# A change to a kernel

A Trainium2 kernel in raw Bass. Each change is traced through the code before it is run; then its result is given, and at the end why.

## The inputs

From the reference program:

~~~python
kernel_name = 'mk_gnn_ffn_d2_gnn_r16_ad7b88'
~~~

The reference program's inputs, by name, type and shape:

~~~text
x: float32 [6250, 256]
src: int32 [100000]
dst: int32 [100000]
edge_weight: float32 [100000]
L0_gnn_W: float32 [256, 256]
L0_gnn_bias: float32 [256]
L0_gnn_gamma: float32 [256]
L0_gnn_beta: float32 [256]
L0_ffn_attention_mask: float32 [8, 1, 1, 256]
L0_ffn_wr: float32 [256, 1]
L0_ffn_br: float32 [1]
L0_ffn_w1: float32 [256, 1024]
L0_ffn_b1: float32 [1024]
L0_ffn_w2: float32 [1024, 256]
L0_ffn_b2: float32 [256]
L1_gnn_W1: float32 [256, 256]
L1_gnn_b1: float32 [256]
L1_gnn_W2: float32 [256, 256]
L1_gnn_b2: float32 [256]
L1_gnn_eps: float32 [1]
L1_gnn_offset: float32 [256]
L1_gnn_scale: float32 [256]
L1_ffn_Wr: float32 [256, 8]
L1_ffn_br: float32 [8]
L1_ffn_ln_g: float32 [8, 256]
L1_ffn_ln_b: float32 [8, 256]
L1_ffn_W1: float32 [8, 256, 1024]
L1_ffn_b1: float32 [8, 1024]
L1_ffn_W2: float32 [8, 1024, 256]
L1_ffn_b2: float32 [8, 256]
~~~

## The kernel

This version passes the check below. Parts that the changes do not touch are left out, as marked.

~~~python
from contextlib import ExitStack, contextmanager
import concourse.bass as bass
from concourse import mybir
ALU = mybir.AluOpType
ACT = mybir.ActivationFunctionType
AX = mybir.AxisListType
F32 = mybir.dt.float32
I32 = mybir.dt.int32
U32 = mybir.dt.uint32
F32R = mybir.dt.float32r
P = 128
D = 256
KD = D // P
N = 6250
NT = -(-N // P)
NLAST = N - (NT - 1) * P
E = 100000
EJ = -(-E // P)
ETAIL = E - (P - 1) * EJ
NB = NT + 1
SORT_J = 23
SORT_STEPS = EJ // SORT_J
PER = 3
CHUNKS = -(-((E + NT * (P - 1)) // P + 1) // 32) * 32
REC = 4
GB = 16
GSEM = 4
STEPS = CHUNKS // GB
BANK = 512
GROUP = 7
GROUPS = NT // GROUP
TOPK = max(1, int(0.5 * N)) - 1
NE = 8
HM = 1024
MT = 2 * P
# ... lines 36 to 43 left out
    def __init__(self, engine, sem):
        self.engine, self.sem, self.base, self.n = engine, sem, 0, 0
# ... lines 46 to 57 left out
def wait(engine, sem, value):
    if not (isinstance(value, int) and value <= 0):
        engine.wait_ge(sem, value)
def build(nc, x, src, dst, edge_weight, g0_w, g0_bias, g0_gamma, g0_beta, f0_wr, f0_br, f0_w1, f0_b1, f0_w2, f0_b2,
          g1_w1, g1_b1, g1_w2, g1_b2, g1_eps, g1_offset, g1_scale, m_wr, m_br, m_g, m_b, m_w1, m_b1, m_w2, m_b2, out):
    dram = lambda name, shape, dt=F32: nc.dram_tensor(name, shape, dt, kind="Internal").ap()
    table = [dram("table0", (NT * P, D)), dram("table1", (NT * P, D))]
# ... lines 65 to 71 left out
    with ctx:
        def sem(name):
            return ctx.enter_context(nc.semaphore(name))
        def sb(name, shape, dt=F32, at=None):
            return (at or ctx).enter_context(nc.sbuf_tensor(name, shape, dt))
        s = Steps(nc.vector, sem("vector_step"))
        dma_open = sem("indirect_dma_open")
        psum = ctx.enter_context(nc.psum_tensor("psum", [P, 8, BANK], F32))
        X = sb("X", [P, NT + 1, D])
        ident = sb("ident", [P, P])
        columns = sb("columns", [P, P])
        before = sb("before", [P, P])
        ones = sb("ones", [P, P])
# ... lines 85 to 87 left out
        stats = sb("stats", [P, NT, 6])
# ... lines 89 to 102 left out
        def row(of, t):
            return of[:, bass.ds(t, 1), :].rearrange("p a d -> p (a d)")
        def group_rows(of, g):
            return of[:, bass.ts(g, GROUP), :]
        def each_group(body):
            for g in range(GROUPS):
                body(g, g, g > 0)
        def over_groups(engine, body):
            body(0, 0, False)
            body(1, 1, False)
            with engine.Fori(1, GROUPS // 2) as i:
                body(2 * i, 0, True)
                body(2 * i + 1, 1, True)
            body(GROUPS - 1, 0, True)
        def row_stats(dve, steps, rows):
            with steps.loop(0, GROUPS, 1) as g:
                for m in range(GROUP):
                    ins = dve.bn_stats(row(stats, g * GROUP + m), row(rows, g * GROUP + m))
                steps(ins)
            row_moments(dve, steps)
        def row_moments(dve, steps):
            mean, var = moments[:, :, 0], moments[:, :, 1]
            steps(dve.tensor_tensor(mean, stats[:, :, 1], stats[:, :, 4], ALU.add))
            steps(dve.tensor_scalar(mean, mean, 0.5, None, ALU.mult))
            steps(dve.tensor_tensor(rstd[:], stats[:, :, 1], stats[:, :, 4], ALU.subtract))
            steps(dve.scalar_tensor_tensor(rstd[:], rstd[:], 0.25, rstd[:], ALU.mult, ALU.mult))
            steps(dve.tensor_tensor(var, stats[:, :, 2], stats[:, :, 5], ALU.add))
            steps(dve.scalar_tensor_tensor(var, var, 1.0 / D, rstd[:], ALU.mult, ALU.add))
# ... lines 131 to 141 left out
        with ExitStack() as scope, nc.Block() as block:
# ... lines 143 to 150 left out
            count = here("count", [P, NB])
# ... lines 152 to 175 left out
            xt = here("xt", [P, PER, KD, P])
# ... lines 177 to 184 left out
            counted = sem("counted")
# ... lines 186 to 195 left out
            turned, turned_out = sem("h_turned"), sem("h_turned_out")
            made, made_out = sem("h_made"), sem("h_made_out")
            stored = [sem(f"h_stored{u}") for u in range(PER)]
            @block.sync
            def _(sp):
# ... lines 201 to 230 left out
            def _(pool):
# ... lines 232 to 248 left out
            def _(dve):
# ... lines 250 to 320 left out
            def _(act):
                def fill(k, u, reused):
                    if reused is not None:
                        act.wait_ge(scattered[u], reused)
                    at = bass.ts(k, SORT_J)
# ... lines 326 to 353 left out
            def _(pe):
                pe.wait_ge(consts_done, 1)
                pe.wait_ge(counted, NB)
                pe.matmul(psum[:, 0, 0:NB], before[:], count[:], start=True, stop=True).then_inc(totals, 1)
                pe.matmul(psum[:, 1, 0:NB], ones[:], count[:], start=True, stop=True).then_inc(totals, 1)
                pe.wait_ge(w0_loaded, 16)
                def tile(t, u, earlier):
# ... lines 361 to 365 left out
                    ins.then_inc(turned, 1)
                    pe.wait_ge(turned_out, t + 1)
                    if earlier is not None:
                        pe.wait_ge(made_out, earlier)
                    for k in range(KD):
                        ins = pe.matmul(psum[:, 2 + PER + u, 0:D], xt[:, u, k, :], w0[:, k, :], start=k == 0, stop=k == KD - 1)
                    ins.then_inc(made, 1)
                for t in range(PER):
                    tile(t, t, None)
                with pe.Fori(1, NT // PER) as i:
                    for u in range(PER):
                        tile(PER * i + u, u, PER * i + (u + 1 - PER))
# ... lines 378 to 397 stand in the diff
            def load(self, sp):
                sp.dma_start(self.w1[:], g1_w1.rearrange("(k p) n -> p k n", p=P)).then_inc(self.loaded, 16)
                sp.dma_start(self.w2[:], g1_w2.rearrange("(k p) n -> p k n", p=P)).then_inc(self.loaded, 16)
                sp.dma_start(self.b1[:], g1_b1).then_inc(self.loaded, 16)
# ... lines 402 to 428 stand in the diff
            def steps_of(self, dve, k, done):
# ... lines 430 to 446 stand in the diff
                dve.wait_ge(self.root_ready, k + 1)
                done(dve.reciprocal(self.root[:], self.root[:]))
                done(dve.scalar_tensor_tensor(row(X, t), self.centred[:], self.root[:, 0:1], row(X, t), ALU.mult, ALU.add))
            def add_offset(self, dve):
                dve.wait_ge(self.loaded, self.LOADS * 16)
                for g in range(GROUPS):
                    ins = dve.tensor_tensor(group_rows(X, g), group_rows(X, g), self.offset[:].unsqueeze(1).to_broadcast([P, GROUP, D]),
                                            ALU.add)
                s(ins)
        def order_finishes(dve):
            chunk_tile_n = chunk_tile[0:1, 0:CHUNKS].rearrange("a (n g) -> a n g", g=GB)[:, :, 0]
            s(dve.tensor_copy(complete[:], chunk_tile_n))
            s(dve.memset(complete[:, 0:1], 0.0))
            s(dve.memset(finished[:, 0:1], 0.0))
            s(dve.tensor_tensor_scan(finished[:, 1:], ones[0:1, 0:STEPS], complete[:], 0.0, ALU.add, ALU.min))
# ... lines 462 to 473 stand in the diff
                got = here("got", [P, 2, GB, D])
# ... lines 475 to 495 stand in the diff
                    sp.dma_start(rec[:, GB:CHUNKS, :], by_chunk[:, GB:CHUNKS, :]).then_inc(rec_in, 16)
                    if through_mlp:
                        tiles_of.load(sp)
                @block.gpsimd
                def _(pool):
                    for n in range(STEPS):
                        u = n % 2
                        if n < 2:
# ... lines 504 to 510 stand in the diff
                                    got[:, u, j, :], None, rows,
                                    bass.IndirectOffsetOnAxis(ap=rec[:, n * GB + j, 0:1].bitcast(U32), axis=0)
                                ).then_inc(gathered[u][g], 16)
                @block.vector
                def _(dve):
                    def make_routes(n, g):
# ... lines 517 to 522 left out
                        ins.then_inc(routed, 1)
                    def add_sums(n, g):
                        first = n * GB + g * GSEM
                        _, tiles = nc.values_load_multi_w_load_instructions(
                            chunk_tile[0:1, first:first + GSEM], engines=(mybir.EngineType.DVE,), min_val=0, max_val=NT - 1,
                            skip_runtime_bounds_check_because="the map is clamped to the tiles")
                        if n + 1 < STEPS:
# ... lines 530 to 624 stand in the diff
                self.ready, self.turned, self.out = sem(name + "ring_ready"), sem(name + "turned"), sem(name + "turned_out")
            def normalise(self, dve, g, u):
                for m in range(GROUP):
                    ins = normalise_tile(dve, self.ring[:, u, m, :], X, g * GROUP + m)
                ins.then_inc(self.ready, 1)
            def turn(self, pe, g, u, m, again):
                if m == 0:
                    pe.wait_ge(self.ready, g + 1)
                if again:
                    pe.wait_ge(self.out, g * GROUP + (m + 1 - GROUP))
                for k in range(KD):
                    ins = pe.transpose(psum[:, m, k * P:(k + 1) * P], self.ring[:, u, m, k * P:(k + 1) * P], ident[:])
                ins.then_inc(self.turned, 1)
        class TokenWeights:
            def __init__(self, scope):
                here = lambda what, shape, dt=F32: sb("f0_" + what, shape, dt, scope)
                self.ht = here("ht", [P, HB * MT])
                self.w1_hi, self.w1_lo = here("w1_hi", [P, KD * HB * P], F32R), here("w1_lo", [P, KD * HB * P], F32R)
                self.w2, self.w2_hi = here("w2", [P, HB * D]), here("w2_hi", [P, HB * D], F32R)
                self.w2_lo = here("w2_lo", [P, HB * D], F32R)
                self.b1, self.b2, self.b2_hi = here("b1", [P, HB]), here("b2", [1, D]), here("b2_hi", [1, D], F32R)
                self.b2_lo, self.ones_r = here("b2_lo", [1, D], F32R), here("ones_r", [1, P], F32R)
                self.loaded, self.high, self.low = sem("f0_weights"), sem("f0_weights_hi"), sem("f0_weights_lo")
            def load(self, sp):
                sp.dma_start(self.ht[:].rearrange("p (k n) -> p k n", k=KD), f0_w1.rearrange("(k p) n -> p k n", p=P)).then_inc(self.loaded, 16)
                sp.dma_start(self.w2[:].rearrange("p (k n) -> p k n", k=HB), f0_w2.rearrange("(k p) n -> p k n", p=P)).then_inc(self.loaded, 16)
                sp.dma_start(self.b1[:], f0_b1).then_inc(self.loaded, 16)
                sp.dma_start(self.b2[:], f0_b2.rearrange("(a n) -> a n", a=1)).then_inc(self.loaded, 16)
            def split_high(self, act):
                act.wait_ge(self.loaded, 64)
                act.copy(self.w1_hi[:], self.ht[:]).then_inc(self.high, 1)
                act.copy(self.w2_hi[:], self.w2[:]).then_inc(self.high, 1)
                act.copy(self.b2_hi[:], self.b2[:]).then_inc(self.high, 1)
                act.copy(self.ones_r[:], ones[0:1, :]).then_inc(self.high, 1)
            def split_low(self, pool):
                pool.wait_ge(self.high, 4)
                pool.tensor_tensor(self.w1_lo[:], self.ht[:], self.w1_hi[:], ALU.subtract).then_inc(self.low, 1)
                pool.tensor_tensor(self.w2_lo[:], self.w2[:], self.w2_hi[:], ALU.subtract).then_inc(self.low, 1)
                pool.tensor_tensor(self.b2_lo[:], self.b2[:], self.b2_hi[:], ALU.subtract).then_inc(self.low, 1)
        HB = HM // P
        assert f0_w1.shape[1] == HM
        token_scope = ctx.enter_context(ExitStack())
        token = TokenWeights(token_scope)
        with ExitStack() as scope, nc.Block() as block:
            here = lambda what, shape, dt=F32: sb("bn_" + what, shape, dt, scope)
# ... lines 670 to 682 stand in the diff
                for to, of in ((gamma, g0_gamma), (beta, g0_beta), (bias, g0_bias)):
                    sp.dma_start(to[:], of).then_inc(params, 16)
                sp.dma_start(wr[:], f0_wr.partition_broadcast(P)).then_inc(params, 16)
                sp.dma_start(f0_br_row[:], f0_br.partition_broadcast(P)).then_inc(params, 16)
                token.load(sp)
                sp.wait_ge(params, 80)
            @block.scalar
# ... lines 690 to 704 stand in the diff
                        act.wait_ge(turn.turned, g * GROUP + (m + 1))
                        act.copy(AT[:, :, bass.ds((g * GROUP + m) * P, P)], psum[:, m, 0:D].rearrange("p (k n) -> p k n", k=KD)
                                 ).then_inc(turn.out, 1)
                over_groups(act, turn_out)
            @block.gpsimd
            def _(pool):
                token.split_low(pool)
                def residual(g, u, again):
                    pool.wait_ge(turn.ready, g + 1)
                    pool.tensor_tensor(group_rows(X, g), group_rows(X, g), turn.ring[:, u, :, :], ALU.add).then_inc(ring_used, 1)
# ... lines 715 to 730 stand in the diff
            def _(dve):
                for k in range(KD):
                    ins = dve.bn_aggr(node_moments[:, k, :], node_stats[:, k, 0:NT, :].rearrange("p i s -> p (i s)"))
                s(ins)
                dve.wait_ge(params, 80)
                dve.tensor_scalar(root[:], node_moments[:, :, 1], 1e-5, None, ALU.add).then_inc(var_ready, 1)
                s(dve.tensor_tensor(shift[:], node_moments[:, :, 0], bias[:], ALU.add))
                s(dve.tensor_tensor(shift[:], bias[:], shift[:], ALU.subtract))
                dve.wait_ge(root_ready, 2)
# ... lines 740 to 754 stand in the diff
                        dve.wait_ge(turn.turned, g * GROUP - GROUP)
                        dve.wait_ge(ring_used, g - 1)
                    turn.normalise(dve, g, u)
                    dve.wait_ge(turn.ready, g + 1)
                    dve.tensor_tensor(scored[:], turn.ring[:, u, :, :], wr[:].unsqueeze(1).to_broadcast([P, GROUP, D]),
                                      ALU.mult).then_inc(score_step, 1)
                    dve.wait_ge(score_step, 2 * g + 1)
                    dve.tensor_reduce(wgt[:, bass.ts(g, GROUP)], scored[:], AX.X, ALU.add).then_inc(score_step, 1)
# ... lines 763 to 765 left out
        class TopK:
            STEPS = 36
            def __init__(self, scope):
# ... lines 769 to 776 left out
                self.counted, self.counted_all, self.done = sem("topk_counted"), sem("topk_all"), sem("topk_done")
            def product(self, pe, n):
                if not isinstance(n, int) or n < 34:
                    pe.wait_ge(self.counted, n + 1)
# ... lines 781 to 785 left out
            def search(self, dve, s):
# ... lines 787 to 789 left out
                counted, counted_all = self.counted, self.counted_all
# ... lines 791 to 837 left out
        with ExitStack() as scope, nc.Block() as block:
            here = lambda what, shape, dt=F32: sb("f0_" + what, shape, dt, scope)
            ht, w1_hi, w1_lo, w2_hi, w2_lo = token.ht, token.w1_hi, token.w1_lo, token.w2_hi, token.w2_lo
            b1, b2_hi, b2_lo, ones_r = token.b1, token.b2_hi, token.b2_lo, token.ones_r
# ... lines 842 to 845 left out
            hid, hid_out, h_hi, h_split = sem("f0_hid"), sem("f0_hid_out"), sem("f0_h_hi"), sem("f0_h_split")
            made, made_out = sem("f0_made"), sem("f0_made_out")
            QUARTER = HB * MT // 4
# ... lines 849 to 851 left out
            def rounds(engine, start, work):
                def at(n, u):
# ... lines 854 to 871 left out
            def _(pe):
# ... lines 873 to 899 left out
            def _(act):
                def work(n, searching, part):
# ... lines 902 to 905 left out
                    if part(1):
                        m, u = part(1)
                        wait(act, made, 2 * (m - 1))
                        for q in range(4):
                            wait(act, h_split, 4 * (m - 1) + (q + 1))
                            for b in range(q * HB // 4, (q + 1) * HB // 4):
                                act.wait_ge(hid, m * HB + (b + 1))
                                act.activation(ht[:, b * MT:(b + 1) * MT], psum[:, 1 + b % 4, 0:MT], ACT.Gelu_apprx_tanh,
                                               bias=b1[:, b:b + 1]).then_inc(hid_out, 1)
                            of = slice(q * QUARTER, (q + 1) * QUARTER)
# ... lines 916 to 926 left out
            def _(pool):
                def work(n, searching, part):
# ... lines 929 to 933 left out
                    if part(1):
                        m, u = part(1)
                        for q in range(4):
                            of = slice(q * QUARTER, (q + 1) * QUARTER)
# ... lines 938 to 941 left out
            def _(dve):
                topk.search(dve, s)
                with s.loop(0, GROUPS, 2) as g:
                    for m in range(GROUP):
                        t = g * GROUP + m
                        own = row(X, t).rearrange("p (k n) -> p k n", k=KD)
                        dve.wait_ge(made_out, t + 1)
# ... lines 949 to 955 left out
        with ExitStack() as scope, nc.Block() as block:
            eps1 = sb("eps1", [P, 1], at=scope)
            eps_in, eps_ready = sem("t1_eps_in"), sem("t1_eps_ready")
            stored = sem("t1_stored")
            turn = Turn("t1_", scope, GROUPS)
            table_rows = table[1].rearrange("(t p) d -> p t d", p=P)
            @block.sync
            def _(sp):
                sp.dma_start(eps1[:], g1_eps.partition_broadcast(P)).then_inc(eps_in, 16)
                def store(g, u, again):
                    sp.wait_ge(turn.ready, g + 1)
                    sp.dma_start(table_rows[:, bass.ts(g, GROUP), :], turn.ring[:, u, :, :]).then_inc(stored, 16)
                each_group(store)
                sp.wait_ge(stored, 16 * GROUPS)
                sp.wait_ge(eps_in, 16)
            @block.scalar
# ... lines 972 to 994 stand in the diff
            C = 2 * NT
            wr, br = here("wr", [P, KD, NE]), here("br", [P, NE])
            xr = here("xr", [P, GROUP, D])
            root2 = here("root2", [P, NT])
            logit, work, work2 = here("logit", [P, NT, NE]), here("work", [P, NT, NE]), here("work2", [P, NT, NE])
# ... lines 1000 to 1009 left out
            at = here("at", [P, C, NE])
# ... lines 1011 to 1017 left out
            turn = Turn("r_", scope, GROUPS)
# ... lines 1019 to 1026 left out
            def _(sp):
# ... lines 1028 to 1043 left out
            def _(act):
# ... lines 1045 to 1047 left out
                def turn_out(g, u, again):
                    for m in range(GROUP):
                        act.wait_ge(turn.turned, g * GROUP + (m + 1))
                        if again or u:
                            act.wait_ge(scored, g * GROUP + (m + 1 - GROUP))
                        act.copy(xr[:, m, :], psum[:, m, 0:D]).then_inc(turn.out, 1)
# ... lines 1054 to 1060 left out
            def _(pe):
# ... lines 1062 to 1089 left out
            def _(dve):
# ... lines 1091 to 1174 left out
        with ExitStack() as scope, nc.Block() as block:
            here = lambda what, shape, dt=F32: sb("e_" + what, shape, dt, scope)
            w1, w2 = here("w1", [P, KD * HM]), here("w2", [P, HB * D])
            w1_hi, w1_lo = here("w1_hi", [P, 2, KD * HM], F32R), here("w1_lo", [P, 2, KD * HM], F32R)
            w2_hi, w2_lo = here("w2_hi", [P, 2, HB * D], F32R), here("w2_lo", [P, 2, HB * D], F32R)
            gain, shift = here("gain", [P, NE, KD]), here("shift", [P, NE, KD])
            b1, b2 = here("b1", [P, NE, HB]), here("b2", [P, NE, D])
            nodes = here("nodes", [P, 2, 2], I32)
            rows = here("rows", [P, 2, 2, D])
            xt = here("xt", [P, KD * MT])
# ... lines 1185 to 1193 left out
            turned, x_ready = sem("e_turned"), sem("e_x_ready")
            hid, hid_out, h_split = sem("e_hid"), sem("e_hid_out"), sem("e_h_split")
            made, made_out = sem("e_made"), sem("e_made_out")
            stored = [sem("e_stored0"), sem("e_stored1")]
            QUARTER = HB * MT // 4
            def rounds(engine, start, work, loop=None):
                def at(n, u, left):
# ... lines 1201 to 1219 left out
            def _(sp):
# ... lines 1221 to 1237 left out
            def _(pool):
# ... lines 1239 to 1256 left out
            def _(pe):
# ... lines 1258 to 1363 left out
        RING = 2 * GROUP
# ... lines 1365 to 1370 left out
            def _(pool):
                for c in range(2 * NT):
                    if c >= RING:
                        pool.wait_ge(added, c - RING + 1)
                    pool.indirect_dma_start(got[:, c % RING, :], None, slots_out,
                                            bass.IndirectOffsetOnAxis(ap=slot[:, c:c + 1].bitcast(U32), axis=0)
                                            ).then_inc(fetched[c % RING // 2], 16)
            @block.vector
            def _(dve):
                with dve.Fori(0, NT // GROUP) as g:
                    for r in range(RING):
                        own = X[:, bass.ds(g * GROUP + r // 2, 1), :].rearrange("p a d -> p (a d)")
                        if r % 2 == 0:
                            dve.wait_ge(fetched[r // 2], (g + 1) * 32)
                        else:
                            dve.wait_ge(added, g * RING + r)
                        dve.scalar_tensor_tensor(own, got[:, r, :], share[:, bass.ds(g * GROUP + r // 2, 1), r % 2], own,
                                                 ALU.mult, ALU.add).then_inc(added, 1)
            @block.sync
            def _(sp):
                with sp.Fori(0, GROUPS - 1) as g:
                    sp.wait_ge(added, (g + 1) * RING)
                    sp.dma_start(by_node(out)[:, bass.ts(g, GROUP), :], group_rows(X, g)).then_inc(stored, 16)
                sp.wait_ge(added, 2 * NT)
                sp.dma_start(by_node(out)[:, NT - GROUP:NT - 1, :], X[:, NT - GROUP:NT - 1, :]).then_inc(stored, 16)
                sp.dma_start(out[(NT - 1) * P:N, :], X[0:NLAST, NT - 1, :]).then_inc(stored, 16)
                sp.wait_ge(stored, 16 * (GROUPS + 1))
# ... lines 1398 to 1427 left out
~~~

## The check

Each version is built for the chip and then run in the instruction-level simulator with its race detector on. The run must end, and the outputs must be finite and agree with the reference within bounds. A version can fail by a data race, a semaphore race, a deadlock, NaN or inf, wrong values, a read of memory that it has not written, or a refusal by the build. The simulator fills memory that was never written with NaN and refuses most reads of bytes that still belong to an earlier tile.

## Change 1, to the kernel above

~~~diff
--- before.py
+++ after.py
@@ -378,20 +378,49 @@
                 tile(NT - 1, 0, NT - PER)
         graph = ctx.enter_context(ExitStack())
         AT = sb("AT", [P, KD, UNITS * MT], at=graph)
+        A = AT[:].rearrange("p k n -> p (k n)").rearrange("p (t d) -> p t d", d=D)
         node_stats = sb("node_stats", [P, KD, NT + 1, 6], at=graph)
         complete = sb("complete", [1, STEPS], at=graph)
         finished = sb("finished", [1, STEPS + 1], at=graph)
-        finish_tile = sb("finish_tile", [1, STEPS + 3], I32, at=graph)
+        finish_tile = sb("finish_tile", [1, STEPS + 4], I32, at=graph)
+        class FinishedTile:
+            def __init__(self, here, name):
+                self.rows = here("rows", [P, D])
+                self.staged, self.turned = sem(name + "staged"), sem(name + "tile_turned")
+            def stage(self, act, k, t):
+                wait(act, self.turned, k)
+                act.copy(self.rows[:], row(A, t)).then_inc(self.staged, 1)
+            def turn(self, pe, k, bank_free, times):
+                wait(pe, bank_free, times)
+                pe.wait_ge(self.staged, k + 1)
+                for i in range(KD):
+                    ins = pe.transpose(psum[:, 7, i * P:(i + 1) * P], self.rows[:, i * P:(i + 1) * P], ident[:])
+                ins.then_inc(self.turned, 1)
+        class NodeStats:
+            def __init__(self, here):
+                self.tile = FinishedTile(here, "g0_")
+                self.counted = sem("g0_counted")
+            def turn(self, pe, k):
+                self.tile.turn(pe, k, self.counted, k)
+            def count(self, dve, k, t, nodes=P):
+                dve.wait_ge(self.tile.turned, k + 1)
+                for i in range(KD):
+                    ins = dve.bn_stats(node_stats[:, i, bass.ds(t, 1), :].rearrange("p a s -> p (a s)"),
+                                       psum[:, 7, i * P:i * P + nodes])
+                ins.then_inc(self.counted, 1)
         class GraphTiles:
             LOADS = 6
             PER_TILE = 5
             def __init__(self, here):
+                self.tile = FinishedTile(here, "g1_")
                 self.w1, self.w2 = here("w1", [P, KD, D]), here("w2", [P, KD, D])
                 self.b1, self.b2 = here("b1", [P, KD]), here("b2", [1, D])
                 self.offset, self.scale = here("offset", [P, D]), here("scale", [P, D])
-                self.hidden, self.centred = here("hidden", [P, KD, P]), here("centred", [P, D])
-                self.stat, self.mean_var, self.root = here("stat", [P, KD, 6]), here("mean_var", [P, 2]), here("root", [P, 1])
+                self.xt, self.hidden = here("xt", [P, KD, P]), here("hidden", [P, KD, P])
+                self.result, self.centred = here("result", [P, D]), here("centred", [P, D])
+                self.stat, self.mean_var, self.root = here("stat", [P, 6]), here("mean_var", [P, 2]), here("root", [P, 1])
                 self.loaded = sem("g1_params")
+                self.xt_out = sem("g1_xt_out")
                 self.hid, self.hid_out, self.made, self.made_out = (sem("g1_" + w) for w in ("hid", "hid_out", "made", "made_out"))
                 self.var_ready, self.root_ready = sem("g1_var"), sem("g1_root")
                 self.step, self.stat_open = sem("g1_tile_step"), sem("g1_stat_open")
@@ -402,27 +431,32 @@
                 sp.dma_start(self.b2[:], g1_b2.rearrange("(a n) -> a n", a=1)).then_inc(self.loaded, 16)
                 sp.dma_start(self.offset[:], g1_offset.partition_broadcast(P)).then_inc(self.loaded, 16)
                 sp.dma_start(self.scale[:], g1_scale.partition_broadcast(P)).then_inc(self.loaded, 16)
-            def result(self, t):
-                return AT[:, :, bass.ts(t, P)]
-            def first_product(self, pe, k, t):
-                wait(pe, self.made_out, k)
+            def turn(self, pe, k):
+                self.tile.turn(pe, k, self.made_out, k)
+            def keep_turned(self, act, k):
+                act.wait_ge(self.tile.turned, k + 1)
+                act.copy(self.xt[:].rearrange("p k n -> p (k n)"), psum[:, 7, 0:D]).then_inc(self.xt_out, 1)
+            def first_product(self, pe, k):
+                pe.wait_ge(self.xt_out, k + 1)
                 for b in range(KD):
                     for i in range(KD):
-                        ins = pe.matmul(psum[:, 7, b * P:(b + 1) * P], self.w1[:, i, b * P:(b + 1) * P],
-                                        AT[:, i, bass.ts(t, P)], start=i == 0, stop=i == KD - 1)
+                        ins = pe.matmul(psum[:, 7, D + b * P:D + (b + 1) * P], self.w1[:, i, b * P:(b + 1) * P],
+                                        self.xt[:, i, :], start=i == 0, stop=i == KD - 1)
                 ins.then_inc(self.hid, 1)
+            def hide(self, act, k):
+                act.wait_ge(self.hid, k + 1)
+                for b in range(KD):
+                    act.activation(self.hidden[:, b, :], psum[:, 7, D + b * P:D + (b + 1) * P], ACT.Relu,
+                                   bias=self.b1[:, b:b + 1]).then_inc(self.hid_out, 1)
             def second_product(self, pe, k):
                 pe.wait_ge(self.hid_out, KD * k + KD)
                 for b in range(KD):
-                    pe.matmul(psum[:, 7, D:2 * D], self.hidden[:, b, :], self.w2[:, b, :], start=b == 0, stop=False)
-                pe.matmul(psum[:, 7, D:2 * D], ones[0:1, :], self.b2[:], start=False, stop=True).then_inc(self.made, 1)
-            def functions(self, act, k, t):
-                act.wait_ge(self.hid, k + 1)
-                for b in range(KD):
-                    act.activation(self.hidden[:, b, :], psum[:, 7, b * P:(b + 1) * P], ACT.Relu,
-                                   bias=self.b1[:, b:b + 1]).then_inc(self.hid_out, 1)
+                    pe.matmul(psum[:, 7, 0:D], self.hidden[:, b, :], self.w2[:, b, :], start=b == 0, stop=False)
+                pe.matmul(psum[:, 7, 0:D], ones[0:1, :], self.b2[:], start=False, stop=True).then_inc(self.made, 1)
+            def keep_result(self, act, k):
+                wait(act, self.step, k * self.PER_TILE - 2)
                 act.wait_ge(self.made, k + 1)
-                act.activation(self.result(t), psum[:, 7, D:2 * D].rearrange("p (k n) -> p k n", k=KD), ACT.Relu).then_inc(self.made_out, 1)
+                act.activation(self.result[:], psum[:, 7, 0:D], ACT.Relu).then_inc(self.made_out, 1)
             def root_of(self, act, k):
                 act.wait_ge(self.var_ready, k + 1)
                 act.activation(self.root[:], self.root[:], ACT.Sqrt).then_inc(self.root_ready, 1)
@@ -430,17 +464,14 @@
                 steps = Steps(dve, self.step)
                 steps.base = k * self.PER_TILE + done
                 return steps
-            def centre(self, dve, k, t):
+            def centre(self, dve, k):
                 done = self.steps_of(dve, k, 0)
-                halves = lambda a: a.rearrange("p (k n) -> p k n", k=KD)
                 dve.wait_ge(self.made_out, k + 1)
-                for i in range(KD):
-                    ins = dve.bn_stats(self.stat[:, i, :], AT[:, i, bass.ts(t, P)])
-                done(ins)
+                done(dve.bn_stats(self.stat[:], self.result[:]))
                 dve.sem_inc(self.stat_open, 1)
-                done(dve.bn_aggr(self.mean_var[:], self.stat[:].rearrange("p k s -> p (k s)")))
+                done(dve.bn_aggr(self.mean_var[:], self.stat[:]))
                 dve.tensor_scalar(self.root[:], self.mean_var[:, 1:2], 1e-10, None, ALU.add).then_inc(self.var_ready, 1)
-                done(dve.scalar_tensor_tensor(halves(self.centred[:]), self.result(t), self.mean_var[:, 0:1], halves(self.scale[:]),
+                done(dve.scalar_tensor_tensor(self.centred[:], self.result[:], self.mean_var[:, 0:1], self.scale[:],
                                               ALU.subtract, ALU.mult))
             def add(self, dve, k, t):
                 done = self.steps_of(dve, k, 3)
@@ -462,12 +493,15 @@
             s(dve.tensor_tensor(complete[:], finished[:, 1:], finished[:, 0:STEPS], ALU.subtract))
             s(dve.scalar_tensor_tensor(complete[:], finished[:, 0:STEPS], -float(NT), complete[:], ALU.add, ALU.mult))
             s(dve.tensor_scalar(finish_tile[:, 0:STEPS], complete[:], float(NT), None, ALU.add))
-            s(dve.tensor_copy(finish_tile[:, STEPS:STEPS + 1], finished[:, STEPS:STEPS + 1]))
-            s(dve.tensor_scalar(finish_tile[:, STEPS + 1:STEPS + 2], finished[:, STEPS:STEPS + 1], float(NT - 2), None, ALU.min))
-            s(dve.tensor_scalar(finish_tile[:, STEPS + 2:STEPS + 3], finished[:, STEPS:STEPS + 1], -1.0, float(STEPS - 1),
-                                ALU.mult, ALU.add))
-        def aggregate(rows, name, banks, through_mlp):
-            since = [next(d for d in range(1, 2 * GB + 1) if banks[(c - d) % (2 * GB)] == banks[c]) for c in range(2 * GB)]
+            last = finished[:, STEPS:STEPS + 1]
+            for at, up_to in ((STEPS, NT - 1), (STEPS + 2, NT - 2)):
+                s(dve.tensor_scalar(last, last, float(up_to), None, ALU.min))
+                s(dve.tensor_copy(finish_tile[:, at:at + 1], last))
+                s(dve.tensor_scalar(finish_tile[:, at + 1:at + 2], last, -1.0, float(STEPS - 1), ALU.mult, ALU.add))
+        def aggregate(rows, name, through_mlp):
+            BANKS = 7
+            GROUPS_OF = GB // GSEM
+            FINISHES = STEPS - 1
             with ExitStack() as scope, nc.Block() as block:
                 here = lambda what, shape, dt=F32: sb(name + what, shape, dt, scope)
                 rec = here("rec", [P, CHUNKS, REC], I32)
@@ -475,21 +509,23 @@
                 route = here("route", [P, 2, GB, P])
                 added = sem(name + "added")
                 first_rec_in, rec_in = sem(name + "first_rec_in"), sem(name + "rec_in")
-                gathered = [[sem(name + f"gathered{u}{g}") for g in range(GB // GSEM)] for u in range(2)]
-                routed, summed = sem(name + "routed"), sem(name + "summed")
-                order_ready = sem(name + "order")
+                gathered = [[sem(name + f"gathered{u}{g}") for g in range(GROUPS_OF)] for u in range(2)]
+                routed, pairs_summed = sem(name + "routed"), sem(name + "pairs_summed")
                 by_chunk = records.rearrange("(q c) f -> q c f", q=P)
-                tiles_of = GraphTiles(here) if through_mlp else None
-                GROUPS_OF = GB // GSEM
-                FINISHES = STEPS - 1
-                def tile_to_finish(n, *engines):
-                    return nc.values_load(finish_tile[0:1, n:n + 1], engines=engines, min_val=0, max_val=NT,
+                tiles_of = GraphTiles(here) if through_mlp else NodeStats(here)
+                def sums_of(c):
+                    return psum[:, c // 2 % BANKS, c % 2 * D:(c % 2 + 1) * D]
+                def tile_to_finish(n, engine):
+                    return nc.values_load(finish_tile[0:1, n:n + 1], engines=(engine,), min_val=0, max_val=NT,
                                           skip_runtime_bounds_check_because="the order is clamped to the tiles")
                 def left_over(engine, body):
-                    first_left = engine.value_load(finish_tile[0:1, STEPS:STEPS + 1], min_val=0, max_val=NT - 1)
-                    ahead = engine.value_load(finish_tile[0:1, STEPS + 2:STEPS + 3], min_val=FINISHES - (NT - 1), max_val=FINISHES)
-                    with engine.Fori(first_left, NT) as t:
+                    end = NT if through_mlp else NT - 1
+                    at = STEPS if through_mlp else STEPS + 2
+                    first_left = engine.value_load(finish_tile[0:1, at:at + 1], min_val=0, max_val=end - 1)
+                    ahead = engine.value_load(finish_tile[0:1, at + 1:at + 2], min_val=FINISHES - (end - 1), max_val=FINISHES)
+                    with engine.Fori(first_left, end) as t:
                         body(t + ahead, t)
+                    return ahead + (NT - 1)
                 @block.sync
                 def _(sp):
                     sp.dma_start(rec[:, 0:GB, :], by_chunk[:, 0:GB, :]).then_inc(first_rec_in, 16)
@@ -504,7 +540,7 @@
                             pool.wait_ge(rec_in if n else first_rec_in, 16)
                         for g in range(GROUPS_OF):
                             if n >= 2:
-                                pool.wait_ge(summed, (n - 2) * GB + (g + 1) * GSEM)
+                                pool.wait_ge(pairs_summed, ((n - 2) * GB + (g + 1) * GSEM) // 2)
                             pool.sem_inc(dma_open, 1)
                             for j in range(g * GSEM, (g + 1) * GSEM):
                                 pool.indirect_dma_start(
@@ -530,95 +566,101 @@
                             make_routes(n + 1, g)
                         for j in range(GSEM):
                             c = first + j
-                            to = AT[:, :, bass.ts(tiles[j], P)]
+                            to = row(A, tiles[j])
                             if j % 2 == 0:
-                                dve.wait_ge(summed, c + 2)
+                                dve.wait_ge(pairs_summed, c // 2 + 1)
                             dve.wait_ge(added, c + 1)
-                            dve.tensor_tensor(to, to, psum[:, banks[c % (2 * GB)], 0:D].rearrange("p (k n) -> p k n", k=KD),
-                                              ALU.add).then_inc(added, 1)
+                            dve.tensor_tensor(to, to, sums_of(c), ALU.add).then_inc(added, 1)
                     for g in range(GROUPS_OF):
                         make_routes(0, g)
                     if through_mlp:
                         tiles_of.add_offset(dve)
                     else:
                         order_finishes(dve)
-                        for k in range(KD):
-                            s(dve.memset(AT[:, k, :], 0.0))
-                    dve.engine_nop().then_inc(order_ready, 1)
+                        s(dve.memset(A, 0.0))
                     dve.engine_nop().then_inc(added, 1)
                     for n in range(STEPS):
                         for g in range(GROUPS_OF):
                             add_sums(n, g)
-                            if n >= 1 and g == 0 and not through_mlp:
-                                node_stats_of(dve, tile_to_finish(n, mybir.EngineType.DVE))
-                            if n >= 2 and g == 0 and through_mlp:
-                                t = tile_to_finish(n - 1, mybir.EngineType.DVE)
-                                tiles_of.centre(dve, n - 2, t)
-                            if n >= 2 and g == 2 and through_mlp:
-                                tiles_of.add(dve, n - 2, t)
+                            if not through_mlp and n >= 1 and g == 3:
+                                tiles_of.count(dve, n - 1, tile_to_finish(n, mybir.EngineType.DVE))
+                            if through_mlp and n >= 2 and g == 1:
+                                tiles_of.centre(dve, n - 2)
+                            if through_mlp and n >= 3 and g == 0:
+                                tiles_of.add(dve, n - 3, tile_to_finish(n - 2, mybir.EngineType.DVE))
                     if through_mlp:
-                        t = tile_to_finish(STEPS - 1, mybir.EngineType.DVE)
-                        tiles_of.centre(dve, FINISHES - 1, t)
-                        tiles_of.add(dve, FINISHES - 1, t)
+                        tiles_of.add(dve, FINISHES - 2, tile_to_finish(STEPS - 2, mybir.EngineType.DVE))
+                        tiles_of.centre(dve, FINISHES - 1)
+                        tiles_of.add(dve, FINISHES - 1, tile_to_finish(STEPS - 1, mybir.EngineType.DVE))
                         def finish(k, t):
-                            tiles_of.centre(dve, k, t)
+                            tiles_of.centre(dve, k)
                             tiles_of.add(dve, k, t)
                         left_over(dve, finish)
                     else:
-                        dve.wait_ge(added, CHUNKS + 1)
-                        first_left = dve.value_load(finish_tile[0:1, STEPS + 1:STEPS + 2], min_val=0, max_val=NT - 2)
-                        with dve.Fori(first_left, NT - 1) as t:
-                            node_stats_of(dve, t)
-                        node_stats_of(dve, NT - 1, NLAST)
+                        last = left_over(dve, lambda k, t: tiles_of.count(dve, k, t))
+                        tiles_of.count(dve, last, NT - 1, NLAST)
                 @block.tensor
                 def _(pe):
                     if through_mlp:
                         pe.wait_ge(tiles_of.loaded, tiles_of.LOADS * 16)
                     for n in range(STEPS):
                         u = n % 2
-                        if through_mlp and n >= 1:
-                            t = tile_to_finish(n, mybir.EngineType.PE)
                         for g in range(GROUPS_OF):
                             pe.wait_ge(routed, n * GROUPS_OF + g + 1)
                             pe.wait_ge(gathered[u][g], (n // 2 + 1) * (16 * GSEM))
                             for j in range(g * GSEM, (g + 1) * GSEM):
-                                c = u * GB + j
-                                if n * GB + j >= since[c]:
-                                    pe.wait_ge(added, n * GB + j + 2 - since[c])
-                                for k in range(KD):
-                                    ins = pe.matmul(psum[:, banks[c], k * P:(k + 1) * P], got[:, u, j, k * P:(k + 1) * P],
-                                                    route[:, u, j, :], start=True, stop=True)
-                                ins.then_inc(summed, 1)
-                            if through_mlp and n >= 1 and g == 1:
-                                pe.wait_ge(added, n * GB + 1)
-                                tiles_of.first_product(pe, n - 1, t)
-                            if through_mlp and n >= 1 and g == 2:
-                                tiles_of.second_product(pe, n - 1)
+                                c = n * GB + j
+                                if c % 2 == 0 and c >= 2 * BANKS:
+                                    pe.wait_ge(added, c - 2 * BANKS + 3)
+                                ins = pe.matmul(sums_of(c), route[:, u, j, :], got[:, u, j, :], start=True, stop=True)
+                                if c % 2 == 1:
+                                    ins.then_inc(pairs_summed, 1)
+                            if through_mlp and n >= 2 and g == 0:
+                                tiles_of.second_product(pe, n - 2)
+                            if n >= 1 and g == 1:
+                                tiles_of.turn(pe, n - 1)
+                            if through_mlp and n >= 1 and g == 3:
+                                tiles_of.first_product(pe, n - 1)
                     if through_mlp:
-                        pe.wait_ge(added, CHUNKS + 1)
+                        tiles_of.second_product(pe, FINISHES - 1)
                         def products(k, t):
-                            tiles_of.first_product(pe, k, t)
+                            tiles_of.turn(pe, k)
+                            tiles_of.first_product(pe, k)
                             tiles_of.second_product(pe, k)
                         left_over(pe, products)
-                if through_mlp:
-                    @block.scalar
-                    def _(act):
+                    else:
+                        last = left_over(pe, lambda k, t: tiles_of.turn(pe, k))
+                        tiles_of.turn(pe, last)
+                @block.scalar
+                def _(act):
+                    if through_mlp:
                         act.wait_ge(tiles_of.loaded, tiles_of.LOADS * 16)
-                        for n in range(1, STEPS):
-                            t = tile_to_finish(n, mybir.EngineType.Activation)
+                    for n in range(1, STEPS):
+                        t = tile_to_finish(n, mybir.EngineType.Activation)
+                        act.wait_ge(added, n * GB + 1)
+                        tiles_of.tile.stage(act, n - 1, t)
+                        if through_mlp:
+                            if n >= 2:
+                                tiles_of.keep_result(act, n - 2)
+                            tiles_of.keep_turned(act, n - 1)
                             if n >= 2:
                                 tiles_of.root_of(act, n - 2)
-                            tiles_of.functions(act, n - 1, t)
+                            tiles_of.hide(act, n - 1)
+                    act.wait_ge(added, CHUNKS + 1)
+                    if through_mlp:
+                        tiles_of.keep_result(act, FINISHES - 1)
                         tiles_of.root_of(act, FINISHES - 1)
                         def finish(k, t):
-                            tiles_of.functions(act, k, t)
+                            tiles_of.tile.stage(act, k, t)
+                            tiles_of.keep_turned(act, k)
+                            tiles_of.hide(act, k)
+                            tiles_of.keep_result(act, k)
                             tiles_of.root_of(act, k)
                         left_over(act, finish)
-        def node_stats_of(dve, t, nodes=P):
-            for k in range(KD):
-                dve.bn_stats(node_stats[:, k, bass.ds(t, 1), :].rearrange("p a s -> p (a s)"),
-                             AT[:, k, bass.ds(t * P, nodes)])
-        aggregate(table[0], "g0_", [c % 8 for c in range(2 * GB)], False)
+                    else:
+                        last = left_over(act, lambda k, t: tiles_of.tile.stage(act, k, t))
+                        tiles_of.tile.stage(act, last, NT - 1)
+        aggregate(table[0], "g0_", False)
         class Turn:
             def __init__(self, name, scope, groups=2):
                 self.ring = sb(name + "ring", [P, groups, GROUP, D], at=scope)
@@ -670,13 +712,12 @@
             node_moments = here("node_moments", [P, KD, 2])
             gamma, beta, bias = here("gamma", [P, KD]), here("beta", [P, KD]), here("bias", [P, KD])
             gain, shift, root = here("gain", [P, KD]), here("shift", [P, KD]), here("root", [P, KD])
-            active = here("active", [P, 2, KD, GROUP * P])
+            diagonal = here("diagonal", [P, 2, KD, P])
             wr = here("wr", [P, D])
             scored = here("scored", [P, GROUP, D])
             turn = Turn("ln1_", scope)
             params = sem("bn_params")
-            coef_ready = sem("bn_coef")
-            activated, back, taken = sem("bn_activated"), sem("bn_back"), sem("bn_taken")
+            diagonal_ready, coef_rows = sem("bn_diagonal"), sem("bn_coef_rows")
             ring_used, score_step = sem("ln1_used"), sem("ln1_score_step")
             @block.sync
             def _(sp):
@@ -690,15 +731,7 @@
             def _(act):
                 act.wait_ge(var_ready, 2)
                 act.activation(root[:], root[:], ACT.Sqrt).then_inc(root_ready, 1)
-                act.wait_ge(coef_ready, 1)
-                def activate(g, u, again):
-                    if again:
-                        act.wait_ge(back, g * GROUP - GROUP)
-                    for k in range(KD):
-                        act.activation(active[:, u, k, :], AT[:, k, bass.ts(g, GROUP * P)], ACT.Relu,
-                                       bias=shift[:, k:k + 1], scale=gain[:, k:k + 1]).then_inc(activated, 1)
                 token.split_high(act)
-                over_groups(act, activate)
                 row_root(act, 3)
                 def turn_out(g, u, again):
                     for m in range(GROUP):
@@ -715,16 +748,12 @@
                 over_groups(pool, residual)
             @block.tensor
             def _(pe):
-                def turn_back(g, u, again):
-                    pe.wait_ge(activated, KD * (g + 1))
-                    for m in range(GROUP):
-                        if again or u:
-                            pe.wait_ge(taken, g * GROUP + (m + 1 - GROUP))
-                        for k in range(KD):
-                            ins = pe.transpose(psum[:, m, k * P:(k + 1) * P], active[:, u, k, m * P:(m + 1) * P], ident[:])
-                        ins.then_inc(back, 1)
-                over_groups(pe, turn_back)
-                pe.wait_ge(taken, NT)
+                pe.wait_ge(diagonal_ready, 1)
+                for v in range(2):
+                    for k in range(KD):
+                        ins = pe.matmul(psum[:, 7, v * D + k * P:v * D + (k + 1) * P], ones[:], diagonal[:, v, k, :],
+                                        start=True, stop=True)
+                ins.then_inc(coef_rows, 1)
                 pe.wait_ge(params, 80)
                 over_groups(pe, lambda g, u, again: [turn.turn(pe, g, u, m, u or again) for m in range(GROUP)])
             @block.vector
@@ -740,15 +769,22 @@
                 s(dve.reciprocal(gain[:], root[:]))
                 s(dve.tensor_tensor(gain[:], gain[:], gamma[:], ALU.mult))
                 s(dve.tensor_tensor(shift[:], shift[:], gain[:], ALU.mult))
-                dve.tensor_tensor(shift[:], shift[:], beta[:], ALU.add).then_inc(coef_ready, 1)
-                def residual(g, u, again):
+                s(dve.tensor_tensor(shift[:], shift[:], beta[:], ALU.add))
+                for v, of in enumerate((gain, shift)):
+                    for k in range(KD):
+                        ins = dve.tensor_scalar(diagonal[:, v, k, :], ident[:], of[:, k:k + 1], None, ALU.mult)
+                ins.then_inc(diagonal_ready, 1)
+                dve.wait_ge(coef_rows, 1)
+                gain_row, shift_row = (psum[:, 7, v * D:(v + 1) * D].unsqueeze(1).to_broadcast([P, GROUP, D]) for v in range(2))
+                for g in range(GROUPS):
+                    h, own = A[:, g * GROUP:(g + 1) * GROUP, :], X[:, g * GROUP:(g + 1) * GROUP, :]
+                    s(dve.tensor_tensor(h, h, gain_row, ALU.mult))
+                    s(dve.tensor_tensor(h, h, shift_row, ALU.add))
+                    s(dve.scalar_tensor_tensor(own, h, 0.0, own, ALU.max, ALU.add))
                     for m in range(GROUP):
-                        dve.wait_ge(back, g * GROUP + (m + 1))
-                        own = row(X, g * GROUP + m)
-                        dve.tensor_tensor(own, own, psum[:, m, 0:D], ALU.add).then_inc(taken, 1)
-                over_groups(dve, residual)
-                dve.wait_ge(taken, NT)
-                row_stats(dve, s, X)
+                        ins = dve.bn_stats(row(stats, g * GROUP + m), row(X, g * GROUP + m))
+                    s(ins)
+                row_moments(dve, s)
                 row_rstd(dve, s, 1e-5, 3)
                 def normalise(g, u, again):
                     if again:
@@ -972,23 +1008,17 @@
             def _(act):
                 row_root(act, 4)
                 act.wait_ge(eps_ready, 1)
-                def turn_out(g, u, again):
-                    for m in range(GROUP):
-                        act.wait_ge(turn.turned, g * GROUP + (m + 1))
-                        act.activation(AT[:, :, bass.ts(g * GROUP + m, P)], psum[:, m, 0:D].rearrange("p (k n) -> p k n", k=KD),
-                                       ACT.Copy, scale=eps1[:, 0:1]).then_inc(turn.out, 1)
-                each_group(turn_out)
-            @block.tensor
-            def _(pe):
-                each_group(lambda g, u, again: [turn.turn(pe, g, u, m, again) for m in range(GROUP)])
+                def keep_own(g, u, again):
+                    act.wait_ge(turn.ready, g + 1)
+                    act.activation(A[:, g * GROUP:(g + 1) * GROUP, :], turn.ring[:, u, :, :], ACT.Copy, scale=eps1[:, 0:1])
+                each_group(keep_own)
             @block.vector
             def _(dve):
                 dve.wait_ge(eps_in, 16)
                 dve.tensor_scalar(eps1[:], eps1[:], 1.0, None, ALU.add).then_inc(eps_ready, 1)
                 row_rstd(dve, s, 1e-5, 4)
                 each_group(lambda g, u, again: turn.normalise(dve, g, u))
-        seven = [c for turn_length in (6, 6, 6, 7, 7) for c in range(turn_length)]
-        aggregate(table[1], "g1_", seven, True)
+        aggregate(table[1], "g1_", True)
         graph.close()
         with ExitStack() as scope, nc.Block() as block:
             here = lambda what, shape, dt=F32: sb("r_" + what, shape, dt, scope)
~~~

### Trace

1. The hunks, in order.
   - Setup: `A` views AT as node rows. `finish_tile` grows to STEPS+4. `FinishedTile` has buffer `rows`, semaphores `staged` and `turned`, and PSUM bank 7. `NodeStats` is new and `GraphTiles` is reworked, adding `xt`, `result` and `xt_out`.
   - GraphTiles methods: `turn`, `keep_turned`, `first_product`, `hide`, `second_product`, `keep_result`, `centre`.
   - `order_finishes`: columns 52 to 55 of `finish_tile`.
   - `aggregate`: 7 paired banks, `pairs_summed` replaces `summed`, `order_ready` is gone, `left_over` is rewritten, and Scalar and Tensor now also process finished tiles in g0.
   - Batch-norm block: `diagonal` and a ones matmul into bank 7; normalisation on Vector in place.
   - t1 block: `keep_own` writes A; the transposes are gone. The second `aggregate` call follows.

2. Constants: NT=49, NLAST=106, CHUNKS=832, STEPS=52, FINISHES=51, GROUPS_OF=4. Growth in SBUF is 1 KiB in g0 and about 3 KiB in g1, while the batch-norm block drops 14336 bytes and adds 2048. No full total can be formed, and the growth is small.

3. Do the paired sums collide in PSUM? `sums_of(c)` is bank `c//2 % 7`, half `c % 2`. Chunks 0 and 1 use bank 0, and 14 and 15 return to it. Tensor at c=14 waits `added >= 14-14+3 = 3`. The nop gives added=1, chunk 0 gives 2, chunk 1 gives 3, so both reads are over. At c=830 the wait is 819, reached once chunk 817 is added. Vector waits `c // 2 + 1`, raised by the odd matmul, before either half is read. The PSUM page of the Trainium skill says matmuls land in issue order, so the odd completion covers the even one. Each group is one `start=True, stop=True` matmul, so clearing the bank's bits costs nothing. Closed.

4. Operand sense: `lhsT=route` [edges, nodes], `rhs=got` [edges, 256], giving [nodes, 256], which is added to `row(A, tiles[j])`. The shapes agree and 256 columns fit half a bank.

5. Gather and route reuse. Pool at n=2, g=0 waits `pairs_summed >= 2`, meaning chunks 0 to 3. At n=51, g=3 it waits (784+16)/2=400, meaning chunks up to 799. Both match the slots being refilled. `make_routes(n+1, g)` comes after Vector consumed all of step n-1, whose pair waits prove those matmuls done. Its inner lines are left out.

6. g0 cycle. Tensor's `turn(n-1)` waits counted ≥ n-1 and staged ≥ n. Scalar's `stage` waits added ≥ 16n+1 and turned ≥ n-1. Vector counts at g=3 after turned ≥ n. At n=1, Vector finishes step 0 (added=17), Scalar stages, Tensor turns after group 1, and Vector counts. At n=51 the count is k=50, and leftovers start at k=51. With `ahead = 51-last`, `t+ahead` begins at 51, and the returned `ahead+48` is one past the iteration t=47. No cycle.

7. Who writes `finish_tile` before Scalar's first load in g0? `finish_tile` is allocated in `graph`, just ahead of `aggregate(table[0], ...)`. Its only writer is `order_finishes(dve)`, inside this same block, after the four `make_routes(0, g)`. Scalar's stream for g0 skips `act.wait_ge(tiles_of.loaded, ...)`, because `through_mlp` is false. Its first instruction for n=1 is `t = tile_to_finish(n, mybir.EngineType.Activation)`, a load of `finish_tile[0:1, 1:2]`. Only afterwards comes `act.wait_ge(added, n * GB + 1)`, value 17.

8. Does anything earlier hold Scalar back? The previous block's exit orders it only against the earlier blocks. The old code incremented `order_ready`, now deleted, but no printed line waited on it; the old g0 had only Vector reading the order. The overview page of the Trainium skill says each engine has its own instruction stream and synchronises only through semaphores. The n=1 load therefore has no edge from Vector's `tensor_scalar(finish_tile[:, 0:STEPS], ...)`. Scalar can load at block start, while Vector is still waiting on records. The pair is unordered on every schedule.

9. Are later loads affected? The n=2 load follows the wait for 17, and `added` becomes 1 only after `order_finishes` with its `s` steps, so n≥2 is ordered. Tensor loads only in `left_over`, after `staged` and `routed` waits. Vector loads its own writes after the `s` steps. In g1 the order was written in an earlier block. The fault is the single n=1 load in g0. What it fetches is whatever the bytes held, and `row(A, t)` would then use a garbage index after `added` reaches 17. Vector's write to those bytes comes before that use.

10. g1 order, middle step n=20. Tensor: `second_product(18)`, `turn(19)` on made_out ≥ 19, `first_product(19)` on xt_out ≥ 20. Scalar: stage 19, keep_result 18 (step ≥ 88, which centre 17 gives as 5·17+3), keep_turned 19, root 18, hide 19. Vector: add 17, centre 18. Bank 7 alternates between halves under `xt_out`, `hid_out` and `made_out`. `root` and `centred` are rewritten only after add 17. The tail runs add 49, centre 50, add 50. Closed.

11. Batch norm. `ones.T @ diag` gives each coefficient in every row, in feature order k·128+j. Each Vector operation has at most one PSUM input, bank 7, while the later turns use banks 0 to 6. `(h max 0) + own` keeps the ReLU and residual. AT is overwritten by `turn_out` only after every `h` read, since normalise follows the `s` chain. Closed.

12. Padding: A covers AT, so the memset clears everything; the padded columns of AT later hold finite values that printed code adds to no real row. `keep_own` covers tiles 0 to 48 and waits `turn.ready`. Closed.

13. Weighing: the certain fault, met at the start of g0, is Scalar's load of `finish_tile[0, 1]` unordered against Vector's write. It may also present as an unwritten read or a bad index. With the race detector on, a read and a write on two engines with no ordering is the likeliest first report, so a data race is forecast.

Verdict before the run: it fails with a data race (chance of passing: 6 in 100).

### Result

The version read memory that it had not written, or went out of bounds.

~~~text
RuntimeError: Attempt to read data for sbuf tensor finish_tile (id: 63) accessed memory that's potentially conflicting with
  - zero (line 76, 
~~~

## Why change 1 failed

Another version passed the same check. Against the failing version:

~~~diff
--- before.py
+++ after.py
@@ -454,7 +454,6 @@
                     pe.matmul(psum[:, 7, 0:D], self.hidden[:, b, :], self.w2[:, b, :], start=b == 0, stop=False)
                 pe.matmul(psum[:, 7, 0:D], ones[0:1, :], self.b2[:], start=False, stop=True).then_inc(self.made, 1)
             def keep_result(self, act, k):
-                wait(act, self.step, k * self.PER_TILE - 2)
                 act.wait_ge(self.made, k + 1)
                 act.activation(self.result[:], psum[:, 7, 0:D], ACT.Relu).then_inc(self.made_out, 1)
             def root_of(self, act, k):
@@ -470,9 +469,9 @@
                 done(dve.bn_stats(self.stat[:], self.result[:]))
                 dve.sem_inc(self.stat_open, 1)
                 done(dve.bn_aggr(self.mean_var[:], self.stat[:]))
-                dve.tensor_scalar(self.root[:], self.mean_var[:, 1:2], 1e-10, None, ALU.add).then_inc(self.var_ready, 1)
                 done(dve.scalar_tensor_tensor(self.centred[:], self.result[:], self.mean_var[:, 0:1], self.scale[:],
                                               ALU.subtract, ALU.mult))
+                dve.tensor_scalar(self.root[:], self.mean_var[:, 1:2], 1e-10, None, ALU.add).then_inc(self.var_ready, 1)
             def add(self, dve, k, t):
                 done = self.steps_of(dve, k, 3)
                 dve.wait_ge(self.root_ready, k + 1)
@@ -636,8 +635,8 @@
                     if through_mlp:
                         act.wait_ge(tiles_of.loaded, tiles_of.LOADS * 16)
                     for n in range(1, STEPS):
+                        act.wait_ge(added, n * GB + 1)
                         t = tile_to_finish(n, mybir.EngineType.Activation)
-                        act.wait_ge(added, n * GB + 1)
                         tiles_of.tile.stage(act, n - 1, t)
                         if through_mlp:
                             if n >= 2:
~~~

The message reports a read of `finish_tile` whose bytes conflict with `zero`. Likely this is an earlier tensor's claim on the same space, since the message is cut off and does not name the reading instruction. The only unprotected reader in the printed lines is Scalar in the first `aggregate`.

With `through_mlp` false it skips the `loaded` wait. Its first instruction is `t = tile_to_finish(n, mybir.EngineType.Activation)` with n=1, a load of column 1. `finish_tile` is newly allocated in `graph`, and its first writes come in `order_finishes(dve)`, after the four `make_routes(0, g)`. The wait `act.wait_ge(added, n * GB + 1)`, value 17, stands after the load, so nothing holds the load back.

The deciding rule is the check's own: most reads of bytes that still belong to an earlier tile are refused, and this load is one of them. The repair puts the wait first. `added` starts rising only with the nop that Vector issues after `order_finishes`, so 17 proves the order was written. This cures the fault.

On a chip the load would be just as unordered (not run). The overview page of the Trainium skill says engines synchronise only through semaphores. Scalar could load a stale index, its runtime bounds check is skipped, and `row(A, t)` could stage a wrong row.

The trace in hindsight. Steps 7 to 9 reached the real cause: the n=1 load in the first `aggregate`, ahead of `act.wait_ge(added, n * GB + 1)`. The false step is 13. It assumed that an unordered read and write would first be reported as a race, and ranked "an unwritten read" below it.

The printed code pointed the other way. The load is Scalar's first instruction, while Vector must pass `make_routes(0, g)` and several chained `s` steps before it writes column 1; step 8 itself has Vector "still waiting on records". The stated check also refuses most reads of bytes that still belong to an earlier tile, and `finish_tile` is newly allocated after the preceding block closed its scope. So at the load no write under that name exists, and the ownership refusal comes first.

The recounted numbers hold: 819 for chunk 830, 400 for the last gather, 88 for `keep_result(18)`, and 14336 against 2048 bytes. The trace named no second fault.

To carry over. When a change gives a new engine a load from a table filled in the same block, check that its wait precedes the first load. If in the simulated run that load runs before the table's first write, expect the unwritten or stale-bytes refusal ahead of a race report.
